# A change to a kernel

A Trainium2 kernel in raw Bass. Each change is traced through the code before it is run; then its result is given, and at the end why.

## The inputs

From the reference program:

~~~python
kernel_name = 'mk_macaron_d1_jaxref_r8_8a8c38'
~~~

The reference program's inputs, by name, type and shape:

~~~text
L0_attn_hidden_states: float32 [1, 1024, 512]
L0_attn_w_qkv: float32 [1536, 512]
L0_attn_q_ln_w: float32 [512]
L0_attn_q_ln_b: float32 [512]
L0_attn_k_ln_w: float32 [512]
L0_attn_k_ln_b: float32 [512]
L0_attn_w_out: float32 [512, 512]
L0_ffn_W_gate: float32 [1376, 512]
L0_ffn_W_up: float32 [1376, 512]
L0_ffn_W_down: float32 [512, 1376]
~~~

## The kernel

This version passes the check below. Parts that the changes do not touch are left out, as marked.

~~~python
from contextlib import ExitStack
import numpy as np
import concourse.bass as bass
from concourse import mybir
F32 = mybir.dt.float32
F32R = mybir.dt.float32r
BF16 = mybir.dt.bfloat16
ALU = mybir.AluOpType
ACT = mybir.ActivationFunctionType
AX_X = mybir.AxisListType.X
P = 128
S = 1024
D = 512
F = 1376
H = 32
HD = D // H
NT = S // P
DT = D // P
HALF = S // 2
HT = NT // 2
FT = -(-F // P)
QH = 4
# ... lines 23 to 34 left out
N_ROWS = ROW_MAX + PARTS
VC = HD + 1
VW = 32
# ... lines 38 to 46 stand in the diff
        _diag = _t // HT == _j
        MAX_CHUNKS.append((_t, _j, (_t % HT + 1) * P if _diag else HALF, (_t % HT) * P if _diag else None))
KEY_GROUPS = [(b, kt, max(b * HALF, kt * P), kt // HT == b) for b in range(2) for kt in range((b + 1) * HT)]
# ... lines 50 to 52 left out
LAG = 6
def groups_of(s):
    return [p - LAG for p in range(NG) if (s > 0 or p >= LAG) and (s < NQ or p < LAG)]
def steps_of(s):
# ... lines 57 to 59 left out
    if s < NQ - 1:
        chunks = [("max", (h, c)) for h in range(QH) for c in range(NC)]
        sizes = [0.2 + MAX_CHUNKS[c][2] / HALF for _, (h, c) in chunks]
        first = LAG if s == 0 else 0
# ... lines 64 to 83 left out
    return sum(len(uses) for place in steps_of(s) for uses in place)
def use_base(s):
    first = n_uses(-1)
# ... lines 87 to 93 left out
def macaron_block(nc, x_in, w_ffn, w_qkv, w_out, ln_w, ln_b, ident_in, ident_b_in, mask_in, bias_q, bias_k, out):
    ctx = ExitStack()
    with ctx:
        at = [-(-nc.sbuf_base // 64) * 64]
        def place(name, shape, dt, offset=None):
            size = int(np.prod(shape[1:])) * (2 if dt == BF16 else 4)
            if offset is None:
                offset, at[0] = at[0], -(-(at[0] + size) // 64) * 64
            return nc.alloc_sbuf_tensor_at(name, shape, dt, offset=offset)
# ... lines 103 to 105 left out
        def sem(name):
            return ctx.enter_context(nc.semaphore(name))
        KB = 1024
        x_tok = place("x_tok", [P, NT, D], F32)
        xnT_at = region(32 * KB)
        xnT_hi = place("xnT_hi", [P, DT, S], F32R, xnT_at)
        xnT_lo = place("xnT_lo", [P, DT, S], F32R, xnT_at + 16 * KB)
        raw = place("raw", [P, 2, FFN_RAW], F32)
        xn = place("xn", [P, HT, D], F32)
        v_aug = place("v_aug", [P, NT, H * VC + HD], F32)
        ident = place("ident", [P, P], F32)
        ident_b = place("ident_b", [P, P], BF16)
        masks = place("masks", [P, 2, P], BF16)
        lnw = place("lnw", [P, 2, DT], F32)
        lnb = place("lnb", [P, 2, DT], F32)
        ln_stat = place("ln_stat", [P, 2, HT, 6], F32)
        ln_mv = place("ln_mv", [P, 2, HT, 2], F32)
        ln_var = place("ln_var", [P, 2, HT], F32)
        ln_rstd = place("ln_rstd", [P, 2, HT], F32)
# ... lines 125 to 129 left out
        A = region(40 * KB)
# ... lines 131 to 142 left out
        maxv = place("maxv", [P, QH, NT], F32, A + 20 * KB + 512)
        maxr = place("maxr", [P, QH * NT], F32, A + 21 * KB)
        max_parts = place("max_parts", [P, PARTS, QH * NT], BF16, A + 21 * KB + 512)
        maxT = place("maxT", [PARTS * QH * NT, P], BF16, A + 22 * KB)
        rsum = place("rsum", [P, 2, HT, QH], F32, A + 23 * KB)
        wout_hi = place("wout_hi", [P, DT, D], F32R, A + 24 * KB)
        wout_lo = place("wout_lo", [P, DT, D], F32R, A + 32 * KB)
        B = region(72 * KB)
        wqk_hi = place("wqk_hi", [P, DT, 2 * D], F32R, B)
# ... lines 152 to 157 stand in the diff
        rows = place("rows", [P, SLOTS, 2, QH, S], BF16, B)
        q_rows, k_rows = rows[:, :, 0], rows[:, :, 1]
        probs = place("probs", [P, 3, QH, HALF], F32, B + 48 * KB)
        v_quad = place("v_quad", [P, SLOTS, NT, QH * VC + HD], F32, xnT_at)
        aT_hi = place("aT_hi", [P, 2, DT, P], F32R, B)
# ... lines 163 to 179 stand in the diff
        ln_stats = sem("ln_stats")
        ln_mean = sem("ln_mean")
        ln_eps = sem("ln_eps")
        ln_rs = sem("ln_rs")
        ln_normed = sem("ln_normed")
        ln_turned = sem("ln_turned")
        ln_hi = sem("ln_hi")
        ln_lo = sem("ln_lo")
# ... lines 188 to 195 left out
        x_added = sem("x_added")
# ... lines 197 to 228 left out
        proj_done = sem("proj_done")
        out_sent = sem("out_sent")
        def atleast(eng, s, value):
            if not isinstance(value, int) or value > 0:
                eng.wait_ge(s, value)
        def wait_down(eng, half, k):
            if not isinstance(k, int) or k >= 2:
                eng.wait_ge(down_done, k + ((FT - 1) * half - 1))
            elif half and k == 0:
# ... lines 238 to 247 stand in the diff
            for place in steps_of(s if isinstance(s, int) else 1):
                for uses in place:
                    for this in uses:
                        k += 1
# ... lines 252 to 282 stand in the diff
                             parts[:, j % 2].rearrange("r n c p t -> r (n c p) t")).then_inc(parts_out[j % 2], 16)
            for j in range(2):
                sp.wait_ge(parts_out[j], 16 * NT // 4)
            def load_rows(g):
                slot, n, heads = g % SLOTS, g * QH * HD // P, slice(g * QH % (P // HD), g * QH % (P // HD) + QH)
                for c, runs in ((0, Q_RUNS), (1, K_RUNS)):
                    row = 0
                    for part, length in runs:
                        src = qk_scr[n, c, part:part + length].rearrange("p (d h) t -> (p d) h t", d=HD)[:, heads, :]
                        sp.dma_start(rows[row:row + length * HD, slot, c, :, :], src).then_inc(rows_in[slot], 16)
                        row += length * HD
                sp.dma_start(rows[ROW_BIAS:ROW_MAX, slot, 0, :, :], bias_q[g]).then_inc(rows_in[slot], 16)
                sp.dma_start(rows[ROW_BIAS:N_ROWS, slot, 1, :, :], bias_k[g]).then_inc(rows_in[slot], 16)
# ... lines 296 to 298 left out
            def move_max(g):
                sp.wait_ge(ring_a_used, use_of(g, ("maxT", None)))
                if g >= 2:
                    sp.wait_ge(max_in[(g - 2) % SLOTS], 16 * ((g - 2) // SLOTS + 1))
                sp.dma_start(max_scr[g % 2].rearrange("p (r c) -> (p r) c", c=P), maxT[:, :]).then_inc(max_out, 16)
                sp.wait_ge(max_out, 16 * (g + 1))
# ... lines 305 to 308 left out
            sp.wait_ge(v_clipped, NT)
            for g in range(SLOTS - 1):
                load_v(g)
            for s in range(NQ):
                move_max(s)
                if s + 2 < NQ:
                    if s > 0:
                        sp.wait_ge(pv_done, NG * s)
# ... lines 317 to 319 left out
            for t in range(NT):
                sp.wait_ge(x_added, 2 * NT + t + 1)
                sp.dma_start(out[t * P:(t + 1) * P, :], x_tok[:, t, :]).then_inc(out_sent, 16)
            sp.wait_ge(out_sent, 16 * NT)
        @block.gpsimd
        def _(pool):
            pool.memset(minus_half[:, :], -0.5).then_inc(half_set, 1)
            pool.wait_ge(half_set, 1)
            def rsqrt(mv_ready, count, mv, var, rstd, eps_sem, rs_sem, done):
                pool.wait_ge(mv_ready, count)
                pool.tensor_scalar(var, mv, EPS, None, ALU.add).then_inc(eps_sem, 1)
                pool.wait_ge(eps_sem, done)
# ... lines 332 to 346 stand in the diff
                      qk_eps, qk_rs, t + 1)
            for l in range(4, 6):
                ln(l)
        @block.tensor
        def _(pe):
            def three_pass(dst, a_hi, a_lo, b_hi, b_lo, start, stop):
# ... lines 353 to 369 stand in the diff
                    pe.wait_ge(w_hi, k * 2 + (2 * r0 + 1))
                    pe.wait_ge(w_lo, k * 2 + (2 * r0 + 1))
                    for which, ps, freed, done in ((0, gate_ps, silu_done, gate_done), (1, up_ps, hid_done, up_done)):
                        atleast(pe, freed, k + (k0 - 1))
                        for dt in range(DT):
                            ins = three_pass(ps[slot][:, :], gu_hi[:, slot, which, dt, :], gu_lo[:, slot, which, dt, :],
                                             xnT_hi[:, dt, tok], xnT_lo[:, dt, tok], dt == 0, dt == DT - 1)
                        ins.then_inc(done, 1)
                def down(k, parity, first=False, last=False):
                    slot = (k0 + parity) % 2
                    pe.wait_ge(w_hi, k * 2 + (2 * r0 + 2))
# ... lines 381 to 388 stand in the diff
                        if last:
# ... lines 390 to 400 stand in the diff
                    down(i * 2 + 2, 0)
# ... lines 402 to 419 stand in the diff
                    for dt in range(DT):
                        w = slice(c * D, (c + 1) * D)
                        ins = three_pass(qk_ps[t % 2][c][:, :], xnT_hi[:, dt, cols], xnT_lo[:, dt, cols],
                                         wqk_hi[:, dt, w], wqk_lo[:, dt, w], dt == 0, dt == DT - 1)
                    ins.then_inc(qk_done, 1)
            def project_v(t):
                cols = slice(t * P, (t + 1) * P)
                atleast(pe, v_clipped, t - 1)
                for dt in range(DT):
                    ins = three_pass(v_ps[t % 2][:, :], xnT_hi[:, dt, cols], xnT_lo[:, dt, cols],
                                     wv_hi[:, dt, :], wv_lo[:, dt, :], dt == 0, dt == DT - 1)
                ins.then_inc(v_done, 1)
            def qk_turn(t):
                pe.wait_ge(qk_normed, t + 1)
                atleast(pe, qkT_done, t)
                for c in range(2):
                    for dt in range(DT):
                        ins = pe.transpose(qkT_ps[c][:, dt * P:(dt + 1) * P], qk[:, t % 2, c, dt * P:(dt + 1) * P],
                                           ident[:, :])
# ... lines 439 to 444 stand in the diff
                if t == 1:
                    qk_turn(NT - 1)
                project_v(t)
            def ring_a_use(s, k, parity, use, slot, next_slot):
                kind, what = use
                ps = ring_a[(parity + k) % RING]
                atleast(pe, ring_a_used, use_base(s) + (k + 1 - RING))
# ... lines 452 to 469 left out
            def scores(s, u, h, slot):
                b, kt, q0, diag = KEY_GROUPS[u % NG]
                width = (b + 1) * HALF - q0
                ps = ring_b[(QH * u + h) % RING]
# ... lines 474 to 480 left out
            def values(s, u, slot):
                b, kt, q0, diag = KEY_GROUPS[u % NG]
                pe.wait_ge(probs_done, s * (NG * QH) + QH * (u + 1))
                if kt == 0:
                    atleast(pe, oT_done, s * 2 + (b - 1 + 2 * (u // NG)))
                for h in range(QH):
                    ins = pe.matmul(o_ps[b][VW * h:VW * (h + 1), q0 - b * HALF:HALF],
                                    v_quad[:, slot, kt, h * VC:h * VC + VW], probs[:, u % 3, h, 0:(b + 1) * HALF - q0],
                                    start=kt == 0, stop=u % NG in HALF_END)
                ins.then_inc(pv_done, 1)
            def step(s, slot, parity, kind):
                next_slot = (slot + 1) % SLOTS
                if kind < NQ - 1:
                    rows_wait(s, next_slot, kind)
                k = 0
                for p, place in enumerate(steps_of(kind)):
                    u = p - LAG
                    active = kind >= 0 and u in groups_of(kind)
                    for h in range(QH):
                        for use in place[h]:
                            ring_a_use(s, k, parity, use, slot, next_slot)
                            k += 1
                        if active:
                            if u == 0 and h == 0:
                                max_wait(s, slot)
                            scores(s, u, h, (slot if u >= 0 else slot - 1) % SLOTS)
                    if kind > 0 and (u - 1 in groups_of(kind) or u - 1 == -LAG - 1) or kind == 0 and u > 0:
                        if u == 1 and kind < NQ:
                            v_wait(s, slot)
                        values(s, u - 1, (slot if u > 0 else slot - 1) % SLOTS)
# ... lines 511 to 537 left out
            def attn_turn(t):
                pe.wait_ge(ring_a_used, last_use)
                atleast(pe, aT_lo_done, t - 1)
                for dt in range(DT):
                    ins = pe.transpose(attnT_ps[t % 2][:, dt * P:(dt + 1) * P], attn[:, t, dt * P:(dt + 1) * P],
                                       ident[:, :])
                ins.then_inc(attn_turned, 1)
            def out_project(t):
                pe.wait_ge(aT_lo_done, t + 1)
                atleast(pe, x_added, NT + t - 1)
                for dt in range(DT):
# ... lines 549 to 575 stand in the diff
                r0, k0 = RAW_FFN[n] + b * FT, (2 * n + b) * FT
                def round_gate_up(k, parity):
                    slot, rs = (k0 + parity) % 2, (r0 + parity) % 2
                    wait_raw(act, r0, k, parity)
                    atleast(act, up_done, k + (k0 - 1))
                    hi_of(gu_hi[:, slot, :, :, :].rearrange("p a b c -> p (a b c)"), raw[:, rs, 0:2 * D])
                def round_down(k, parity):
                    slot, rs = (k0 + parity) % 2, (r0 + parity) % 2
                    wait_down(act, 2 * n + b, k)
                    hi_of(dn_hi[:, slot, :], raw[:, rs, 2 * D:])
                def step(k, parity, more=True):
                    slot = (k0 + parity) % 2
                    if more:
                        round_gate_up(k + 1, 1 - parity)
                    act.wait_ge(gate_done, k + (k0 + 1))
                    atleast(act, hid_done, k + (k0 - 1))
                    act.activation(silu[:, slot, :], gate_ps[slot][:, :], ACT.Silu).then_inc(silu_done, 1)
                    act.wait_ge(hid_done, k + (k0 + 1))
                    wait_down(act, 2 * n + b, k)
# ... lines 595 to 621 stand in the diff
                    for dt in range(DT):
                        ins = act.activation(qkT[:, slot, c, dt, :], qkT_ps[c][:, dt * P:(dt + 1) * P], ACT.Identity,
                                             bias=lnb[:, c, dt:dt + 1], scale=lnw[:, c, dt:dt + 1])
# ... lines 625 to 628 left out
                for c in range(2):
                    ins = act.activation(parts[:, pair, :, c, 0, cols], qkT[:, slot, c, :, :], ACT.Copy)
                ins.then_inc(part0_done, 1)
                act.wait_ge(rest1_done, t + 1)
# ... lines 633 to 642 stand in the diff
                    act.wait_ge(ring_a_done, use_of(s, ("out", b)))
                act.activation(oT[:, b, :], o_ps[b][:, :], ACT.Copy).then_inc(oT_done, 1)
            def step(s, kind):
                for u in groups_of(kind):
                    b, kt, q0, diag = KEY_GROUPS[u % NG]
                    width = (b + 1) * HALF - q0
                    atleast(act, pv_done, s * NG + (u - 2))
                    for h in range(QH):
                        act.wait_ge(ring_b_done, s * (NG * QH) + (QH * u + h + 1))
                        act.activation(probs[:, u % 3, h, 0:width], ring_b[(QH * u + h) % RING][:, 0:width],
                                       ACT.Exp).then_inc(probs_done, 1)
                    if u == 0 and kind > 0:
                        read_outputs(s - 1, 1)
                    if u == HALF_END[0] + 1:
                        read_outputs(s, 0)
            step(0, 0)
            with act.Fori(0, (NQ - 2) // SLOTS) as i:
                for c in range(SLOTS):
                    step(i * SLOTS + (1 + c), 1)
# ... lines 662 to 704 stand in the diff
                r0, k0 = RAW_FFN[n] + b * FT, (2 * n + b) * FT
                def split_gate_up(k, parity):
                    slot, rs = (k0 + parity) % 2, (r0 + parity) % 2
                    wait_raw(dve, r0, k, parity)
                    dve.wait_ge(w_hi, k * 2 + (2 * r0 + 1))
                    atleast(dve, up_done, k + (k0 - 1))
                    lo_of(gu_lo[:, slot, :, :, :].rearrange("p a b c -> p (a b c)"), raw[:, rs, 0:2 * D],
                          gu_hi[:, slot, :, :, :].rearrange("p a b c -> p (a b c)"))
                def split_down(k, parity):
                    slot, rs = (k0 + parity) % 2, (r0 + parity) % 2
                    dve.wait_ge(w_hi, k * 2 + (2 * r0 + 2))
# ... lines 716 to 724 stand in the diff
                    atleast(dve, hid_hi_done, k + (k0 - 1))
                    dve.tensor_tensor(hid[:, slot, :], up_ps[slot][:, :], silu[:, slot, :],
                                      ALU.mult).then_inc(hid_done, 1)
                    dve.wait_ge(hid_hi_done, k + (k0 + 1))
                    dve.wait_ge(hid_done, k + (k0 + 1))
# ... lines 730 to 766 stand in the diff
                for c in range(2):
                    dve.wait_ge(qk_done, 2 * t + c + 1)
                    atleast(dve, qk_turned, t - 1)
                    dve.tensor_scalar(qk[:, slot, c, :], qk_ps[slot][c][:, :], CLIP, -CLIP, ALU.min,
                                      ALU.max).then_inc(clipped, 1)
                for c in range(2):
                    dve.wait_ge(clipped, 2 * t + c + 1)
                    dve.bn_stats(qk_stat[:, slot, c, :], qk[:, slot, c, :]).then_inc(qk_stats, 1)
# ... lines 775 to 786 left out
            def rest1(t):
                slot, pair, cols = t % 2, (t // 2) % 2, slice((t % 2) * P, (t % 2 + 1) * P)
# ... lines 789 to 794 left out
            def rest2(t):
                slot, pair, cols = t % 2, (t // 2) % 2, slice((t % 2) * P, (t % 2 + 1) * P)
                dve.wait_ge(part1_done, t + 1)
                for c in range(2):
                    ins = dve.tensor_tensor(parts[:, pair, :, c, 2, cols], qkT_rest[:, slot, c, :, :],
                                            parts[:, pair, :, c, 1, cols], ALU.subtract)
# ... lines 801 to 805 left out
                                  ALU.max).then_inc(v_clipped, 1)
            for t in range(NT):
                qk_clip(t)
                if t > 1:
                    rest2(t - 2)
# ... lines 811 to 816 stand in the diff
            v_clip(1)
# ... lines 818 to 829 stand in the diff
                dve.wait_ge(ring_a_done, use_base(s) + (k + 1))
                if kind == "max":
                    h, c = what
                    dve.reduce_max(maxp[:, h, c:c + 1], ps[:, 0:MAX_CHUNKS[c][2]], AX_X).then_inc(ring_a_used, 1)
                elif kind == "maxT":
                    atleast(dve, max_out, s * 16)
                    dve.tensor_copy(maxT[:, :], ps[0:PARTS * QH * NT, 0:P // 2].bitcast(BF16)).then_inc(ring_a_used, 1)
                else:
                    store_outputs(s - 1, what, ps)
            def split_max(s):
# ... lines 840 to 846 left out
                dve.tensor_scalar(max_parts[:, 0, :], flat, -1.0, None, ALU.mult).then_inc(max_step, 1)
                dve.wait_ge(max_step, n0 + 3)
                dve.scalar_tensor_tensor(out=maxr[:, :], in0=flat, scalar=-1.0, in1=max_parts[:, 0, :], op0=ALU.mult,
                                         op1=ALU.subtract).then_inc(max_step, 1)
# ... lines 851 to 853 left out
                dve.tensor_tensor(max_parts[:, 2, :], maxr[:, :], max_parts[:, 1, :],
                                  ALU.subtract).then_inc(max_parts_done, 1)
            def store_outputs(s, b, ps):
# ... lines 857 to 859 left out
                if isinstance(s, int):
                    dst = attn[:, b * HT:(b + 1) * HT, s * QH * HD:(s + 1) * QH * HD]
                else:
                    dst = attn[:, b * HT:(b + 1) * HT, bass.ds(s * (QH * HD), QH * HD)]
                dve.tensor_tensor(dst.rearrange("p t (h c) -> p t h c", c=HD), o[:, :, :, 0:HD],
                                  rsum[:, b, :, :].unsqueeze(3).to_broadcast([P, HT, QH, HD]),
                                  ALU.mult).then_inc(ring_a_used, 1)
            def step(s, parity, kind):
                k = 0
                if 0 <= kind < NQ:
                    split_max(s)
                for place in steps_of(kind):
                    for uses in place:
                        for use in uses:
                            ring_a_use(s, k, parity, use)
                            k += 1
# ... lines 876 to 882 left out
            step(NQ, use_base(NQ) % RING, NQ)
            def attn_rest(t):
                dve.wait_ge(aT_hi_done, t + 1)
                dve.tensor_tensor(aT_lo[:, t % 2, :, :], attnT_ps[t % 2][:, :].rearrange("p (a b) -> p a b", b=P),
                                  aT_hi[:, t % 2, :, :].bitcast(F32), ALU.subtract).then_inc(aT_lo_done, 1)
            attn_rest(0)
            for t in range(NT):
                if t + 1 < NT:
# ... lines 891 to 902 stand in the diff
    rest, found = np.asarray(a, np.float32), []
    for _ in range(PARTS):
        part = (rest.view(np.uint32) & np.uint32(0xFFFF0000)).view(np.float32)
# ... lines 906 to 908 left out
def _bias_rows():
    slope = (1.0 / np.power(2.0, np.arange(1, H + 1) * (8 / H))).astype(np.float32)
# ... lines 911 to 927 left out
def kernel(L0_attn_hidden_states, L0_attn_w_qkv, L0_attn_q_ln_w, L0_attn_q_ln_b, L0_attn_k_ln_w, L0_attn_k_ln_b,
# ... lines 929 to 931 left out
    f32 = lambda a: np.asarray(a)
    w_ffn = np.zeros((FT, P, FFN_RAW), np.float32)
    for n, w in enumerate((f32(L0_ffn_W_gate), f32(L0_ffn_W_up))):
        padded = np.zeros((FT * P, D), np.float32)
        padded[0:F] = w
        w_ffn[:, :, n * D:(n + 1) * D] = padded.reshape(FT, P, DT, P).transpose(0, 3, 2, 1).reshape(FT, P, D)
    padded = np.zeros((FT * P, D), np.float32)
    padded[0:F] = f32(L0_ffn_W_down).T
# ... lines 940 to 947 stand in the diff
        "x": f32(L0_attn_hidden_states).reshape(S, D),
        "w_ffn": w_ffn,
        "w_qkv": w_qkv,
        "w_out": w_out,
        "ln_w": column(L0_attn_q_ln_w, L0_attn_k_ln_w),
        "ln_b": column(L0_attn_q_ln_b, L0_attn_k_ln_b),
# ... lines 954 to 962 left out
    x, w_f, w_q, w_o, l_w, l_b, ident, ident_b, masks, bias_q, bias_k = args
# ... lines 964 to 966 left out
~~~

## The check

Each version is built for the chip and then run in the instruction-level simulator with its race detector on. The run must end, and the outputs must be finite and agree with the reference within bounds. A version can fail by a data race, a semaphore race, a deadlock, NaN or inf, wrong values, a read of memory that it has not written, or a refusal by the build. The simulator fills memory that was never written with NaN and refuses most reads of bytes that still belong to an earlier tile. The race detector takes semaphore waits and drains, with what follows from them, as order. Queue order serves between TensorE's matmuls and transposes, except in the row-tile case below; on another engine it does not order a compute instruction's write after an earlier compute instruction's read, whatever the distance. It also counts as data races, when nothing orders them, two engines on one PSUM bank and 32-partition quadrant, reads included; two matmuls from different row tiles of one tiling mode into one bank and quadrant; and two Pool instructions in which different Q7 cores both read or both write the same 16 partitions, the cores being counted from each operand's start partition. A wait on an engine's compute instruction covers its earlier compute instructions. Most reads of SBUF or PSUM bytes last written under another tensor's name are refused, padding included.

## Change 1, to the kernel above

~~~diff
--- before.py
+++ after.py
@@ -38,9 +38,10 @@
 SLOTS = 3
 RING = 3
 FFN_RAW = 3 * D
-RAW_FFN = (0, 2 * FT + 6)
-RAW_QKV = 2 * FT
-RAW_OUT = RAW_QKV + DT
+RAW_FFN = (0, 2 * FT)
+PAIRS = (FT - 3) // 2
+assert PAIRS == DT
+LN_INSIDE = {(0, 0): 1, (0, 1): 2, (1, 0): 5}
 MAX_CHUNKS = []
 for _t in range(NT):
     for _j in range(_t // HT + 1):
@@ -152,6 +153,7 @@
         wqk_lo = place("wqk_lo", [P, DT, 2 * D], F32R, B + 16 * KB)
         wv_hi = place("wv_hi", [P, DT, D], F32R, B + 32 * KB)
         wv_lo = place("wv_lo", [P, DT, D], F32R, B + 40 * KB)
+        raw_qkv = place("raw_qkv", [P, DT, 3 * D], F32, B + 48 * KB)
         qk = place("qk", [P, 2, 2, D], F32, B + 48 * KB)
         qkT = place("qkT", [P, 2, 2, DT, P], F32, B + 56 * KB)
         qkT_rest = place("qkT_rest", [P, 2, 2, DT, P], F32, B + 64 * KB)
@@ -163,17 +165,26 @@
         aT_lo = place("aT_lo", [P, 2, DT, P], F32R, B + 4 * KB)
         bank = [ctx.enter_context(nc.psum_tensor(f"bank{i}", [P, 512], F32)) for i in range(8)]
         gate_ps, up_ps, y_ps = bank[0:2], bank[2:4], bank[4:8]
-        lnT_ps = bank[0:4]
+        lnT_ps = {0: bank[0:4], 3: bank[4:6], 4: bank[0:4]}
+        for l in LN_INSIDE.values():
+            lnT_ps[l] = y_ps
         qk_ps, v_ps, qkT_ps = [bank[0:2], bank[2:4]], bank[4:6], bank[6:8]
         ring_a, ring_b, o_ps = bank[0:3], bank[3:6], bank[6:8]
         proj_ps, attnT_ps = bank[4:6], bank[6:8]
         qk_scr = nc.dram_tensor("qk_scr", (DT, 2, PARTS, P, S), BF16, kind="Internal").ap()
         max_scr = nc.dram_tensor("max_scr", (2, PARTS, QH * S), BF16, kind="Internal").ap()
+        ident_loaded = sem("ident_loaded")
         const_in = sem("const_in")
         x_loaded = [sem(f"x_loaded{i}") for i in range(NT)]
         raw_in = [sem(f"raw_in{i}") for i in range(2)]
+        raw_qkv_in = sem("raw_qkv_in")
+        raw_out_in = sem("raw_out_in")
         w_hi = sem("w_hi")
         w_lo = sem("w_lo")
+        wqkv_hi_done = sem("wqkv_hi_done")
+        wqkv_lo_done = sem("wqkv_lo_done")
+        wout_hi_done = sem("wout_hi_done")
+        wout_lo_done = sem("wout_lo_done")
         half_set = sem("half_set")
         q_scaled = sem("q_scaled")
         v_ones = sem("v_ones")
@@ -238,10 +249,10 @@
                 eng.wait_ge(down_done, (FT - 1) * half)
             elif half:
                 eng.wait_ge(y_done, HT * half)
-        def wait_raw_at(eng, r):
-            eng.wait_ge(raw_in[r % 2], 16 * (r // 2 + 1))
         def wait_raw(eng, r0, k, parity):
             eng.wait_ge(raw_in[(r0 + parity) % 2], (k + (r0 - (r0 + parity) % 2 + 2)) * 8)
+        def lnT_bank(l, t):
+            return lnT_ps[l][t % len(lnT_ps[l])]
         last_use = use_base(NQ) + n_uses(NQ)
         def use_of(s, use):
             k = 0
@@ -252,31 +263,41 @@
                         if this == use:
                             return use_base(s) + k
             raise ValueError(use)
-        constants = ((ident, ident_in), (ident_b, ident_b_in), (masks, mask_in), (lnw, ln_w), (lnb, ln_b))
+        constants = ((ident_b, ident_b_in), (masks, mask_in), (lnw, ln_w), (lnb, ln_b))
+        LN_BEHIND = NT - 1 - HT
         block = ctx.enter_context(nc.Block())
         @block.sync
         def _(sp):
-            for t in range(NT):
+            def load_x(t):
                 sp.dma_start(x_tok[:, t, :], x_in[t * P:(t + 1) * P, :]).then_inc(x_loaded[t], 16)
-                if t == 0:
-                    for dst, src in constants:
-                        sp.dma_start(dst[tuple(slice(None) for _ in src.shape)], src).then_inc(const_in, 16)
             def load_raw(r, parity, src, width):
                 atleast(sp, w_hi, 2 * r - 2)
                 atleast(sp, w_lo, 2 * r - 2)
                 sp.dma_start(raw[:, parity, 0:width], src).then_inc(raw_in[parity], 16)
+            def load_first(n):
+                load_raw(RAW_FFN[n], RAW_FFN[n] % 2, w_ffn[0], FFN_RAW)
             def load_ffn(n):
                 for b in range(2):
                     r0 = RAW_FFN[n] + b * FT
-                    load_raw(r0, r0 % 2, w_ffn[0], FFN_RAW)
+                    if b:
+                        load_raw(r0, r0 % 2, w_ffn[0], FFN_RAW)
                     with sp.Fori(0, (FT - 1) // 2) as i:
                         for c in range(2):
                             load_raw(i * 2 + (r0 + 1 + c), (r0 + 1 + c) % 2, w_ffn[i * 2 + (1 + c)], FFN_RAW)
+                    if n == 0 and b == 0:
+                        sp.dma_start(raw_qkv[:, :, :], w_qkv).then_inc(raw_qkv_in, 16)
+            for t in range(HT):
+                load_x(t)
+            sp.dma_start(ident[:, :], ident_in).then_inc(ident_loaded, 16)
+            load_first(0)
+            for t in range(HT, NT):
+                load_x(t)
+            for dst, src in constants:
+                sp.dma_start(dst[tuple(slice(None) for _ in src.shape)], src).then_inc(const_in, 16)
             load_ffn(0)
-            for dt in range(DT):
-                load_raw(RAW_QKV + dt, (RAW_QKV + dt) % 2, w_qkv[dt], 3 * D)
-            for j in range(2):
-                load_raw(RAW_OUT + j, (RAW_OUT + j) % 2, w_out[j], 2 * D)
+            load_first(1)
+            sp.wait_ge(ln_turned, HT * 4)
+            sp.dma_start(xn[:, :, :], w_out).then_inc(raw_out_in, 16)
             for j in range(NT // 2):
                 sp.wait_ge(part2_done, 2 * j + 2)
                 sp.dma_start(qk_scr.rearrange("n c p r t -> r (n c p) t")[:, :, j * 2 * P:(j + 1) * 2 * P],
@@ -332,15 +353,16 @@
                 pool.tensor_tensor(rstd, var, minus_half[:, 0:var.shape[1]], ALU.pow).then_inc(rs_sem, 1)
             def ln(l):
                 b = l % 2
-                rsqrt(ln_mean, HT * (l + 1), ln_mv[:, b, :, 1], ln_var[:, b, :], ln_rstd[:, b, :],
-                      ln_eps, ln_rs, l + 1)
+                for t in range(HT):
+                    n = HT * l + t + 1
+                    rsqrt(ln_mean, n, ln_mv[:, b, t, 1:2], ln_var[:, b, t:t + 1], ln_rstd[:, b, t:t + 1],
+                          ln_eps, ln_rs, n)
+            ln(0)
             pool.wait_ge(const_in, 16 * len(constants))
             for a in (lnw, lnb):
                 pool.tensor_scalar(a[:, 0, :], a[:, 0, :], SCALE, None, ALU.mult).then_inc(q_scaled, 1)
-            for l in range(2):
-                ln(l)
             pool.memset(v_aug[:, :, :], 1.0).then_inc(v_ones, 1)
-            for l in range(2, 4):
+            for l in range(1, 4):
                 ln(l)
             for t in range(NT):
                 rsqrt(qk_mean, t + 1, qk_mv[:, t % 2, :, 1], qk_var[:, t % 2, :], qk_rstd[:, t % 2, :],
@@ -353,17 +375,16 @@
                 pe.matmul(dst, a_hi, b_hi, start=start, stop=False)
                 pe.matmul(dst, a_hi, b_lo, start=False, stop=False)
                 return pe.matmul(dst, a_lo, b_hi, start=False, stop=stop)
-            def ln_turn(l):
-                for t in range(HT):
-                    n = HT * l + t
-                    pe.wait_ge(ln_normed, n + 1)
-                    atleast(pe, ln_lo, n + 1 - HT)
-                    for dt in range(DT):
-                        ins = pe.transpose(lnT_ps[t][:, dt * P:(dt + 1) * P], xn[:, t, dt * P:(dt + 1) * P],
-                                           ident[:, :])
-                    ins.then_inc(ln_turned, 1)
+            def ln_turn(l, t):
+                n, ps = HT * l + t, lnT_bank(l, t)
+                pe.wait_ge(ln_normed, n + 1)
+                if t >= len(lnT_ps[l]):
+                    pe.wait_ge(ln_lo, n + 1 - len(lnT_ps[l]))
+                for dt in range(DT):
+                    ins = pe.transpose(ps[:, dt * P:(dt + 1) * P], xn[:, t, dt * P:(dt + 1) * P], ident[:, :])
+                ins.then_inc(ln_turned, 1)
             def ffn(n, b):
-                r0, k0, y0 = RAW_FFN[n] + b * FT, (2 * n + b) * FT, 2 * n + b
+                r0, k0, inside = RAW_FFN[n] + b * FT, (2 * n + b) * FT, LN_INSIDE.get((n, b))
                 tok = slice(b * HALF, (b + 1) * HALF)
                 def gate_up(k, parity):
                     slot = (k0 + parity) % 2
@@ -381,8 +402,10 @@
                     pe.wait_ge(w_lo, k * 2 + (2 * r0 + 2))
                     pe.wait_ge(hid_lo_done, k + (k0 + 1))
                     for t in range(HT):
-                        if first and y0:
-                            pe.wait_ge(x_added, 2 * NT if y0 == 2 else (2 * NT if n else 0) + t + 1)
+                        if first and inside:
+                            pe.wait_ge(ln_lo, HT * inside + t + 1)
+                        elif first:
+                            pe.wait_ge(x_added, NT * (2 * n) + t + 1)
                         cols = slice(t * P, (t + 1) * P)
                         ins = three_pass(y_ps[t][:, :], hid_hi[:, slot, cols], hid_lo[:, slot, cols],
                                          dn_hi[:, slot, :], dn_lo[:, slot, :], first, last)
@@ -390,11 +413,14 @@
                             ins.then_inc(y_done, 1)
                     if not last:
                         ins.then_inc(down_done, 1)
-                pe.wait_ge(ln_lo, HT * (2 * n + b + (2 if n else 0) + 1))
+                pe.wait_ge(ln_lo, HT * (4 * n + b + 1))
                 gate_up(0, 0)
                 gate_up(1, 1)
+                if inside:
+                    for t in range(HT):
+                        ln_turn(inside, t)
                 down(0, 0, first=True)
-                with pe.Fori(0, (FT - 3) // 2) as i:
+                with pe.Fori(0, PAIRS) as i:
                     gate_up(i * 2 + 2, 0)
                     down(i * 2 + 1, 1)
                     gate_up(i * 2 + 3, 1)
@@ -402,18 +428,19 @@
                 gate_up(FT - 1, 0)
                 down(FT - 2, 1)
                 down(FT - 1, 0, last=True)
-            pe.wait_ge(const_in, 16 * len(constants))
-            ln_turn(0)
-            ln_turn(1)
+            pe.wait_ge(ident_loaded, 16)
+            for t in range(HT):
+                ln_turn(0, t)
             ffn(0, 0)
             ffn(0, 1)
-            ln_turn(2)
-            ln_turn(3)
             def project_qk(t):
                 if t == 0:
-                    pe.wait_ge(w_hi, 2 * (RAW_QKV + DT))
-                    pe.wait_ge(w_lo, 2 * (RAW_QKV + DT))
-                    pe.wait_ge(ln_lo, HT * 4)
+                    pe.wait_ge(wqkv_hi_done, 2 * DT)
+                    pe.wait_ge(wqkv_lo_done, 2 * DT)
+                if t < HT:
+                    pe.wait_ge(ln_lo, HT * 3)
+                else:
+                    pe.wait_ge(ln_lo, HT * 3 + t - HT + 1)
                 cols = slice(t * P, (t + 1) * P)
                 for c in range(2):
                     atleast(pe, clipped, 2 * (t - 2) + c + 1)
@@ -439,6 +466,11 @@
                 ins.then_inc(qk_turned, 1)
             for t in range(NT):
                 project_qk(t)
+                if 0 < t <= HT // 2:
+                    for c in range(2):
+                        ln_turn(3, 2 * (t - 1) + c)
+                if t == HT // 2 + 1:
+                    pe.wait_ge(const_in, 16 * len(constants))
                 if t > 0:
                     qk_turn(t - 1)
             for t in range(NT):
@@ -549,27 +581,25 @@
                     ins = three_pass(proj_ps[t % 2][:, :], aT_hi[:, t % 2, dt, :], aT_lo[:, t % 2, dt, :],
                                      wout_hi[:, dt, :], wout_lo[:, dt, :], dt == 0, dt == DT - 1)
                 ins.then_inc(proj_done, 1)
-            pe.wait_ge(w_hi, 2 * (RAW_OUT + 2))
-            pe.wait_ge(w_lo, 2 * (RAW_OUT + 2))
+            pe.wait_ge(wout_hi_done, 1)
+            pe.wait_ge(wout_lo_done, 1)
             attn_turn(0)
             for t in range(NT):
                 if t + 1 < NT:
                     attn_turn(t + 1)
                 out_project(t)
-            ln_turn(4)
-            ln_turn(5)
+                if 0 <= t - LN_BEHIND < HT:
+                    ln_turn(4, t - LN_BEHIND)
             ffn(1, 0)
             ffn(1, 1)
         @block.scalar
         def _(act):
-            def ln_round(l):
-                b = l % 2
-                for t in range(HT):
-                    n = HT * l + t
-                    cols = slice((b * HT + t) * P, (b * HT + t + 1) * P)
-                    act.wait_ge(ln_turned, n + 1)
-                    act.activation(xnT_hi[:, :, cols], lnT_ps[t][:, :].rearrange("p (a b) -> p a b", b=P),
-                                   ACT.Copy).then_inc(ln_hi, 1)
+            def ln_round(l, t):
+                b, n = l % 2, HT * l + t
+                cols = slice((b * HT + t) * P, (b * HT + t + 1) * P)
+                act.wait_ge(ln_turned, n + 1)
+                act.activation(xnT_hi[:, :, cols], lnT_bank(l, t)[:, :].rearrange("p (a b) -> p a b", b=P),
+                               ACT.Copy).then_inc(ln_hi, 1)
             def hi_of(dst, src):
                 act.activation(dst, src, ACT.Copy).then_inc(w_hi, 1)
             def ffn(n, b):
@@ -595,27 +625,34 @@
                     act.activation(hid_hi[:, slot, :], hid[:, slot, :], ACT.Copy).then_inc(hid_hi_done, 1)
                     if more:
                         round_down(k + 1, 1 - parity)
-                round_gate_up(0, 0)
-                round_down(0, 0)
-                for k in range(2):
-                    step(k, k)
-                with act.Fori(0, (FT - 3) // 2) as i:
+                if b == 0:
+                    round_gate_up(0, 0)
+                    if n == 0:
+                        for t in range(HT):
+                            ln_round(0, t)
+                    round_down(0, 0)
+                step(0, 0)
+                if (n, b) in LN_INSIDE:
+                    for t in range(HT):
+                        ln_round(LN_INSIDE[n, b], t)
+                step(1, 1)
+                with act.Fori(0, PAIRS) as i:
                     step(i * 2 + 2, 0)
                     step(i * 2 + 3, 1)
-                step(FT - 1, 0, more=False)
-            ln_round(0)
-            ln_round(1)
+                    if (n, b) == (0, 1):
+                        act.wait_ge(raw_qkv_in, 16)
+                        for dst, cols in ((wqk_hi, slice(0, 2 * D)), (wv_hi, slice(2 * D, 3 * D))):
+                            act.activation(dst[:, bass.ds(i, 1), :], raw_qkv[:, bass.ds(i, 1), cols],
+                                           ACT.Copy).then_inc(wqkv_hi_done, 1)
+                step(FT - 1, 0, more=b == 0)
             ffn(0, 0)
             ffn(0, 1)
-            ln_round(2)
-            ln_round(3)
-            for dt in range(DT):
-                wait_raw_at(act, RAW_QKV + dt)
-                for dst, cols in ((wqk_hi, slice(0, 2 * D)), (wv_hi, slice(2 * D, 3 * D))):
-                    hi_of(dst[:, dt, :], raw[:, (RAW_QKV + dt) % 2, cols])
             act.wait_ge(q_scaled, 2)
             for t in range(NT):
                 slot, pair, cols = t % 2, (t // 2) % 2, slice((t % 2) * P, (t % 2 + 1) * P)
+                if t < HT // 2:
+                    for c in range(2):
+                        ln_round(3, 2 * t + c)
                 act.wait_ge(qk_turned, t + 1)
                 atleast(act, rest1_done, t - 1)
                 for c in range(2):
@@ -633,10 +670,8 @@
                 for c in range(2):
                     ins = act.activation(parts[:, pair, :, c, 1, cols], qkT_rest[:, slot, c, :, :], ACT.Copy)
                 ins.then_inc(part1_done, 1)
-            for j in range(2):
-                wait_raw_at(act, RAW_OUT + j)
-                for piece in range(2):
-                    hi_of(wout_hi[:, 2 * j + piece, :], raw[:, (RAW_OUT + j) % 2, piece * D:(piece + 1) * D])
+            act.wait_ge(raw_out_in, 16)
+            act.activation(wout_hi[:, :, :], xn[:, :, :], ACT.Copy).then_inc(wout_hi_done, 1)
             def read_outputs(s, b):
                 act.wait_ge(pv_done, s * NG + (HALF_END[b] + 1))
                 if not (isinstance(s, int) and s == 0):
@@ -662,43 +697,48 @@
             step(NQ - 1, NQ - 1)
             step(NQ, NQ)
             read_outputs(NQ - 1, 1)
-            for t in range(NT):
+            def attn_round(t):
                 act.wait_ge(attn_turned, t + 1)
                 atleast(act, proj_done, t - 1)
                 act.activation(aT_hi[:, t % 2, :, :], attnT_ps[t % 2][:, :].rearrange("p (a b) -> p a b", b=P),
                                ACT.Copy).then_inc(aT_hi_done, 1)
-            ln_round(4)
-            ln_round(5)
-            act.wait_ge(proj_done, NT)
+            attn_round(0)
+            for t in range(NT):
+                if t + 1 < NT:
+                    attn_round(t + 1)
+                if 0 <= t - LN_BEHIND < HT:
+                    ln_round(4, t - LN_BEHIND)
             ffn(1, 0)
             ffn(1, 1)
         @block.vector
         def _(dve):
-            def ln_norm(l):
+            def ln_stat_of(l, t):
                 b = l % 2
+                if l < 2:
+                    dve.wait_ge(x_loaded[b * HT + t], 16)
+                else:
+                    dve.wait_ge(x_added, (l // 2 - 1) * NT + b * HT + t + 1)
+                dve.bn_stats(ln_stat[:, b, t, :], x_tok[:, b * HT + t, :]).then_inc(ln_stats, 1)
+                dve.wait_ge(ln_stats, HT * l + t + 1)
+                dve.bn_aggr(ln_mv[:, b, t, :], ln_stat[:, b, t, :]).then_inc(ln_mean, 1)
+            def ln_norm(l, t):
+                b = l % 2
+                dve.wait_ge(ln_mean, HT * l + t + 1)
+                dve.wait_ge(ln_rs, HT * l + t + 1)
+                atleast(dve, ln_turned, HT * (l - 1) + t + 1)
+                if l == 4:
+                    dve.wait_ge(wout_lo_done, 1)
+                dve.tensor_scalar(xn[:, t, :], x_tok[:, b * HT + t, :], ln_mv[:, b, t, 0:1],
+                                  ln_rstd[:, b, t:t + 1], ALU.subtract, ALU.mult).then_inc(ln_normed, 1)
+            def ln_rest(l, t):
+                b, n = l % 2, HT * l + t
+                cols = slice((b * HT + t) * P, (b * HT + t + 1) * P)
+                dve.wait_ge(ln_hi, n + 1)
+                dve.tensor_tensor(xnT_lo[:, :, cols], lnT_bank(l, t)[:, :].rearrange("p (a b) -> p a b", b=P),
+                                  xnT_hi[:, :, cols].bitcast(F32), ALU.subtract).then_inc(ln_lo, 1)
+            def each(f, l):
                 for t in range(HT):
-                    if l < 2:
-                        dve.wait_ge(x_loaded[b * HT + t], 16)
-                    else:
-                        dve.wait_ge(x_added, (l // 2 - 1) * NT + b * HT + t + 1)
-                    dve.bn_stats(ln_stat[:, b, t, :], x_tok[:, b * HT + t, :]).then_inc(ln_stats, 1)
-                for t in range(HT):
-                    dve.wait_ge(ln_stats, HT * l + t + 1)
-                    dve.bn_aggr(ln_mv[:, b, t, :], ln_stat[:, b, t, :]).then_inc(ln_mean, 1)
-                dve.wait_ge(ln_mean, HT * (l + 1))
-                dve.wait_ge(ln_rs, l + 1)
-                for t in range(HT):
-                    atleast(dve, ln_turned, HT * (l - 1) + t + 1)
-                    dve.tensor_scalar(xn[:, t, :], x_tok[:, b * HT + t, :], ln_mv[:, b, t, 0:1],
-                                      ln_rstd[:, b, t:t + 1], ALU.subtract, ALU.mult).then_inc(ln_normed, 1)
-            def ln_rest(l):
-                b = l % 2
-                for t in range(HT):
-                    n = HT * l + t
-                    cols = slice((b * HT + t) * P, (b * HT + t + 1) * P)
-                    dve.wait_ge(ln_hi, n + 1)
-                    dve.tensor_tensor(xnT_lo[:, :, cols], lnT_ps[t][:, :].rearrange("p (a b) -> p a b", b=P),
-                                      xnT_hi[:, :, cols].bitcast(F32), ALU.subtract).then_inc(ln_lo, 1)
+                    f(l, t)
             def lo_of(dst, src, hi):
                 dve.tensor_tensor(dst, src, hi.bitcast(F32), ALU.subtract).then_inc(w_lo, 1)
             def ffn(n, b):
@@ -716,9 +756,13 @@
                     wait_down(dve, 2 * n + b, k)
                     lo_of(dn_lo[:, slot, :], raw[:, rs, 2 * D:], dn_hi[:, slot, :])
                 def step(k, parity, more=True):
-                    slot = (k0 + parity) % 2
                     if more:
                         split_gate_up(k + 1, 1 - parity)
+                    gated(k, parity)
+                    if more:
+                        split_down(k + 1, 1 - parity)
+                def gated(k, parity):
+                    slot = (k0 + parity) % 2
                     dve.wait_ge(silu_done, k + (k0 + 1))
                     dve.wait_ge(up_done, k + (k0 + 1))
                     atleast(dve, hid_lo_done, k + (k0 - 1))
@@ -730,37 +774,47 @@
                     wait_down(dve, 2 * n + b, k)
                     dve.tensor_tensor(hid_lo[:, slot, :], hid[:, slot, :], hid_hi[:, slot, :].bitcast(F32),
                                       ALU.subtract).then_inc(hid_lo_done, 1)
-                    if more:
-                        split_down(k + 1, 1 - parity)
-                split_gate_up(0, 0)
-                split_down(0, 0)
-                for k in range(2):
-                    step(k, k)
-                with dve.Fori(0, (FT - 3) // 2) as i:
+                if b == 0:
+                    split_gate_up(0, 0)
+                    if n == 0:
+                        each(ln_rest, 0)
+                    split_down(0, 0)
+                else:
+                    add_y(n, 0)
+                inside = LN_INSIDE.get((n, b))
+                split_gate_up(1, 1)
+                if inside:
+                    each(ln_stat_of, inside)
+                gated(0, 0)
+                split_down(1, 1)
+                if inside:
+                    each(ln_norm, inside)
+                    each(ln_rest, inside)
+                step(1, 1)
+                with dve.Fori(0, PAIRS) as i:
                     step(i * 2 + 2, 0)
                     step(i * 2 + 3, 1)
-                step(FT - 1, 0, more=False)
+                    if (n, b) == (0, 1):
+                        for c, (lo, hi, cols) in enumerate(((wqk_lo, wqk_hi, slice(0, 2 * D)),
+                                                            (wv_lo, wv_hi, slice(2 * D, 3 * D)))):
+                            dve.wait_ge(wqkv_hi_done, i * 2 + (c + 1))
+                            dve.tensor_tensor(lo[:, bass.ds(i, 1), :], raw_qkv[:, bass.ds(i, 1), cols],
+                                              hi[:, bass.ds(i, 1), :].bitcast(F32),
+                                              ALU.subtract).then_inc(wqkv_lo_done, 1)
+                step(FT - 1, 0, more=b == 0)
+            def add_y(n, b):
                 for t in range(HT):
                     dve.wait_ge(y_done, HT * (2 * n + b) + t + 1)
                     dve.scalar_tensor_tensor(out=x_tok[:, b * HT + t, :], in0=y_ps[t][:, :], scalar=0.5,
                                              in1=x_tok[:, b * HT + t, :], op0=ALU.mult,
                                              op1=ALU.add).then_inc(x_added, 1)
-            ln_norm(0)
-            ln_norm(1)
-            ln_rest(0)
-            ln_rest(1)
+            each(ln_stat_of, 0)
+            each(ln_norm, 0)
             ffn(0, 0)
             ffn(0, 1)
-            ln_norm(2)
-            ln_norm(3)
-            ln_rest(2)
-            ln_rest(3)
-            for dt in range(DT):
-                wait_raw_at(dve, RAW_QKV + dt)
-                for n, (dst, hi, cols) in enumerate(((wqk_lo, wqk_hi, slice(0, 2 * D)),
-                                                     (wv_lo, wv_hi, slice(2 * D, 3 * D)))):
-                    dve.wait_ge(w_hi, 2 * (RAW_QKV + dt) + n + 1)
-                    lo_of(dst[:, dt, :], raw[:, (RAW_QKV + dt) % 2, cols], hi[:, dt, :])
+            add_y(0, 1)
+            each(ln_stat_of, 3)
+            each(ln_norm, 3)
             dve.wait_ge(v_ones, 1)
             def qk_clip(t):
                 slot = t % 2
@@ -811,6 +865,9 @@
                 qk_norm(t)
                 if t > 0:
                     rest1(t - 1)
+                if t < HT // 2:
+                    for c in range(2):
+                        ln_rest(3, 2 * t + c)
             rest2(NT - 2)
             v_clip(0)
             rest1(NT - 1)
@@ -818,12 +875,9 @@
             rest2(NT - 1)
             for t in range(2, NT):
                 v_clip(t)
-            for j in range(2):
-                wait_raw_at(dve, RAW_OUT + j)
-                for piece in range(2):
-                    dve.wait_ge(w_hi, 2 * (RAW_OUT + j) + piece + 1)
-                    lo_of(wout_lo[:, 2 * j + piece, :], raw[:, (RAW_OUT + j) % 2, piece * D:(piece + 1) * D],
-                          wout_hi[:, 2 * j + piece, :])
+            dve.wait_ge(wout_hi_done, 1)
+            dve.tensor_tensor(wout_lo[:, :, :], xn[:, :, :], wout_hi[:, :, :].bitcast(F32),
+                              ALU.subtract).then_inc(wout_lo_done, 1)
             def ring_a_use(s, k, parity, use):
                 kind, what = use
                 ps = ring_a[(parity + k) % RING]
@@ -891,12 +945,15 @@
                     attn_rest(t + 1)
                 dve.wait_ge(proj_done, t + 1)
                 dve.tensor_tensor(x_tok[:, t, :], proj_ps[t % 2][:, :], x_tok[:, t, :], ALU.add).then_inc(x_added, 1)
-            ln_norm(4)
-            ln_norm(5)
-            ln_rest(4)
-            ln_rest(5)
+                if t < HT:
+                    ln_stat_of(4, t)
+                if 0 < t <= HT:
+                    ln_norm(4, t - 1)
+                if 0 <= t - LN_BEHIND < HT:
+                    ln_rest(4, t - LN_BEHIND)
             ffn(1, 0)
             ffn(1, 1)
+            add_y(1, 1)
 def _bf16_bits(a):
     return (np.ascontiguousarray(a, np.float32).view(np.uint32) >> 16).astype(np.uint16)
 def _bf16_parts(a):
@@ -940,8 +997,8 @@
     w_ffn[:, :, 2 * D:] = padded.reshape(FT, P, D)
     by_feature = np.arange(D).reshape(DT, P // HD, HD).transpose(0, 2, 1).ravel()
     order = np.concatenate([by_feature, D + by_feature, 2 * D + np.arange(D)])
-    w_qkv = np.ascontiguousarray(f32(L0_attn_w_qkv)[order].T).reshape(DT, P, 3 * D)
-    w_out = f32(L0_attn_w_out).T.reshape(2, 2, P, D).transpose(0, 2, 1, 3).reshape(2, P, 2 * D)
+    w_qkv = np.ascontiguousarray(f32(L0_attn_w_qkv)[order].T.reshape(DT, P, 3 * D).transpose(1, 0, 2))
+    w_out = f32(L0_attn_w_out).T.reshape(DT, P, D).transpose(1, 0, 2)
     column = lambda a, b: np.stack([f32(a)[by_feature].reshape(DT, P).T,
                                    f32(b)[by_feature].reshape(DT, P).T], axis=1)
     arrays = {
~~~

### Trace

**1. Hunks in order.**
- Constants: RAW_FFN becomes (0, 22); RAW_QKV and RAW_OUT go; PAIRS and LN_INSIDE are added.
- SBUF: raw_qkv at B+48 KB.
- PSUM: lnT_ps becomes per-l, using banks 0-3, 4-5 or 4-7. Seven semaphores are added.
- SP: new load order, one DMA for qkv, w_out into xn, early load of round 22.
- Pool: rsqrt runs per tile.
- PE: layernorm turns move inside ffn, the projections and the output loop.
- ACT and DVE: the same interleave, last step with more=b==0, qkv split inside the Fori, `proj_done, NT` wait removed.
- Host: w_qkv and w_out are [P, DT, ...].

**2. Constants and layout.** F=1376 gives FT=11, PAIRS=4=DT, so the assert holds. r0 and k0 are both 0, 11, 22, 33. raw_qkv takes 4·1536·4 = 24 KB at B+48, ending exactly at 72 KB. wqk_hi/lo and wv_hi/lo fill B+0 to B+48, so nothing printed clashes during the FFN. The FFN buffers' own lines are left out; by shape they sum to 40 KB, the size of A.

**3. Raw rounds.** Round r adds 2 to w_hi and 2 to w_lo. `load_raw` waits 2r-2, meaning rounds through r-2. Round 11 waits 20. ACT reads it in step(10) as k=11, parity 1: raw_in[1] ≥ (11+0-1+2)·8 = 96 = 6 loads (1,3,5,7,9,11). Round 22 waits 42 and is read at (22+2)·8 = 192 = 12 loads. All readers of round 20 have passed by then, so no increment mixes into an older wait. The call of load_ffn(1) is left out; with b=0 it starts at round 23.

**4. Prefetch across halves.** Can `step(FT - 1, 0, more=b == 0)` overwrite live weights? Slot 1 was last used by round 9. `round_gate_up(11)` waits up_done ≥ 10. `round_down(11)` goes through wait_down(half 0, k=11): down_done ≥ 11-1 = 10, which is down(9). PE issues gate_up(10), down(9), down(10), and none needs round 11. In the next half k=1 waits y_done ≥ 4. The order of w_lo stays g10, d10, g11, d11, g12, as PE counts.

**5. ffn(0,0) with l=1.** PE: ln_lo ≥ 4, gate_up(0), gate_up(1), ln_turn(1,0..3) into banks 4-7, down(0). DVE: g0, rest 0, d0, g1, stats 1, gated(0), d1, norm 1, rest 1. ACT: g0, round 0, d0, g1, silu, hid_hi, d1, round 1. gate_up(1) needs w_lo ≥ 3 (g1), which precedes everything that waits on PE's turns. d1 on DVE needs w_hi ≥ 4, which ACT issues after hid_hi and before round 1. down(0) waits ln_lo ≥ 5..8 bank by bank, and ln_rest has waited ln_hi, so both readers are finished.

**6. ffn(0,1) with l=2.** Could the turns hit y_ps before add_y has read it? DVE runs `add_y(n, 0)` first, x_added 1..4, then stats 2 and norm 2; PE waits ln_normed 9..12, which covers those reads. xnT's first half is rewritten after ln_turned, which covers ffn(0,0)'s matmuls, while ffn(0,1) reads the second half. gate_up(0) uses slot 1 and waits silu_done ≥ 10, index 9.

**7. Statistics.** Pool's count 4l+t+1 matches ln_mean. All operands are [P,1] and minus_half is sliced to 1. For reuse of ln_var at l=2, DVE waited ln_rs for l=0 before issuing ln_mean 9, and Pool waits that. ln_stat is reused after ln_mean was waited. Pool does ln(0) before const_in, and minus_half was set under half_set.

**8. qkv split in the Fori.** Trips i=0..3 write all four dt slices. hi_done reaches 8; DVE waits 2i+1 and 2i+2, ending at 8. PE waits 2·DT on both. qk later overwrites raw_qkv, but qk_clip waits qk_done, which follows those waits; qkT follows qk_turned. Each byte of wqk is written under its own name before its read.

**9. Projection phase, l=3 on two banks.** PE t=0: qk 0. t=1: qk 1, turns 0 and 1, qk_turn 0. t=2: qk 2, turns 2 and 3. Turn 2 waits ln_lo ≥ 16-1-2 = 13, from DVE's t=0 tail, which needs ACT's round(3,0) and PE's t=1 turn. project_qk(1) has no wait on DVE's t=1, so there is no cycle. ACT t=0 later waits rest1_done 1: DVE t=1 runs clip 1, norm 1, rest1(0) before ln_rest(3,2). Project t=4 waits ln_lo 13 and t=7 waits 16. project_v then takes banks 4 and 5 with ln_lo 16 already met. qk_turn(0) in banks 6 and 7 follows qk_normed, after add_y(0,1).

**10. w_out in xn.** SP waits ln_turned 16, so every transpose of l=0..3 is complete. ACT waits raw_out_in, DVE waits wout_hi_done, and norm(4) waits wout_lo_done. The name and F32 shape [128,4,512] agree. On the host, reshape(DT,P,D) gives the same block dt as 2j+piece. Its transpose is not contiguous; the lines that pass the arrays are left out, so this stays a small doubt.

**11. Output phase, LN_BEHIND=3.** PE t=3 does turn(4,0), needing ln_normed 17 from DVE t=1. DVE t=3 needs ln_hi 17 from ACT t=3. The last turn is at t=6, with ln_normed 20 from DVE t=4. No loop closes back. Banks 0-3 were ring banks: last_use was waited for ring_a, and probs_done for the Exp reads of bank 3.

**12. The removed proj_done wait.** ACT may now write gu_hi and dn_hi while out_project(7) reads wout at A+24..40 KB. If gate/up and down weights fill A+0..24 (16+8 KB), they miss it; those placements are left out. attn is free, since attn_round(7) waited attn_turned 8. silu waits gate_done 23, behind out_project(7) on PE, and hid, hid_hi and hid_lo follow it. The last DMA of maxT is ordered through max_out, max_in and the scores.

**13. ffn(1,0), ffn(1,1).** l=5 turns into banks 4-7 after DVE's last projection add, since ln_normed 21 follows it. ln_lo ≥ 20 and 24 match. ffn(1,1) waits x_added ≥ 17..20, exactly add_y(1,0). add_y(1,1) gives 21..24, and SP's output waits are 17..24.

**14. Constants.** ident has its own semaphore. ACT reads lnw and lnb after q_scaled, which follows Pool's const_in. PE waits const_in 64 at t=3, before any mask use.

**15. Weighing.** No printed line gives a race, a cycle or a wrong count. The riskiest access is the early gu_hi/dn_hi write of ffn(1,0) beside out_project(7). Against attn it is closed by `act.wait_ge(attn_turned, t + 1)`; against wout it rests on the 24 KB offset and the unseen placements. The forecast is a pass, with a race there as the runner-up.

Verdict before the run: it passes the check (chance of passing: 84 in 100).

### Result

The version passed the check.

## Why change 1 passed

A near version deadlocked:

~~~text
DeadlockException: Deadlock detected!
simulate(): machine quiescent with 33 timeline(s) still parked — deadlock:
  core 0 I-1297: parked on SemWait { wait: SyncWait { sync_type: semaphore, id: 148, ant_name: Some("qk_normed"), wait_mode: sem_ge_imm, wait_value: Some(3), wait_reg: None }, receive_overhead_ns: 12 }
  core 0 I-202: parked on SemWait { wait: SyncWait { sync_type: semaphore, id: 154, ant_name: Some("part2_done"), wait_mode: sem_ge_imm, wait_value: Some(2), wait_reg: None }, receive_overhead_ns: 0 }
[cut]
~~~

From that version to this one:

~~~diff
--- before.py
+++ after.py
@@ -864,9 +864,9 @@
                     rest2(t - 2)
                 qk_norm(t)
+                if t > 0:
+                    rest1(t - 1)
                 if t < HT // 2:
                     for c in range(2):
                         ln_rest(3, 2 * t + c)
-                if t > 0:
-                    rest1(t - 1)
             rest2(NT - 2)
             v_clip(0)
~~~

The tightest place is the DVE loop of the projection phase, where the layernorm tiles of l=3 share queues with the q/k work. At t=1, `ln_rest(3, 2)` waits ln_hi 15. ACT issues the `ln_round(3, 2)` that raises it at the top of its own t=1, behind its whole t=0 body. That body holds `act.wait_ge(rest1_done, t + 1)`, value 1. In the passing version `rest1(t - 1)`, here rest1(0), stands before the `ln_rest` calls on DVE, so ACT leaves t=0 and no cycle closes.

The near version puts rest1(0) behind `ln_rest(3, 2)`: DVE waits for ACT's t=1 and ACT waits for DVE's rest1(0). The message fits. The parked wait on qk_normed 3 is PE's `qk_turn(2)`: DVE has issued qk_norm for t=0 and 1 and cannot reach t=2. SP is parked on part2_done 2 because rest2(0) also stands in DVE's t=2. Both are likely victims; the printed part of the message does not name the DVE and ACT pair.

The rule comes from the code (program order plus these waits) and from the Trainium skill's PSUM page, which states that the ScalarE and VectorE queues are strict FIFO.

The trace in hindsight. Step 9 decided it: it traced ACT's wait for rest1_done 1 and placed rest1(0) before `ln_rest(3, 2)` on DVE, exactly the order the near version reverses. Step 15 ranked the early gu_hi/dn_hi write beside out_project(7) as riskiest, rather than this order. Steps 2 and 12 rested on left-out placements, step 3 on the unseen call of load_ffn(1), and step 10 on the unseen passing of the host arrays. The pass settles these for the checker: no race with wout_hi or wout_lo was reported, and the transposed w_out arrived with right values. It settles nothing about the chip.

To carry over. When work for one phase is interleaved into another phase's loop on two in-order queues, check at the first trips that each wait's producer on the other queue is not itself behind a wait for something issued later on this queue.
